# A change to a kernel

A Trainium2 kernel in raw Bass. Each change is traced through the code before it is run; then its result is given, and at the end why.

## The inputs

From the reference program:

~~~python
kernel_name = 'mk_xattn_ffn_d1_seqx_r2_5c1a54'
~~~

The reference program's inputs, by name, type and shape:

~~~text
x: float32 [2, 1024, 2048]
ctx_4096: float32 [2, 2048, 2048]
L0_xattn_x1_scale: float32 [1]
L0_xattn_x1_zp: float32 [1]
L0_xattn_x2_scale: float32 [1]
L0_xattn_x2_zp: float32 [1]
L0_ffn_w_gate: float32 [1024, 2048]
L0_ffn_s_wgate: float32 [1024]
L0_ffn_w_up: float32 [1024, 2048]
L0_ffn_s_wup: float32 [1024]
L0_ffn_w_down: float32 [2048, 1024]
L0_ffn_s_wdown: float32 [2048]
L0_ffn_inv_gate: float32 [2048]
L0_ffn_inv_up: float32 [2048]
L0_ffn_inv_inter: float32 [1024]
~~~

## The kernel

This version passes the check below. Parts that the changes do not touch are left out, as marked.

~~~python
import concourse.bass as bass
from concourse import mybir
from contextlib import ExitStack
EPS = 1e-5
QUANT_FLOOR = 1e-8
INV_QMAX = 1.0 / 127.0
LIMIT = 10.0
CENTRE = 128.0
EXPONENT = 0x7F800000
def build(nc, x, ctx_t, params, w_gu, sw_gu, w_dn, sw_dn, inv_gate, inv_up, inv_inter, out):
    fp32, fp16, bf16 = mybir.dt.float32, mybir.dt.float16, mybir.dt.bfloat16
    u8, i8, u32 = mybir.dt.uint8, mybir.dt.int8, mybir.dt.uint32
    ALU, ACT, AX = mybir.AluOpType, mybir.ActivationFunctionType, mybir.AxisListType
    B, M, D = x.shape
    I = inv_inter.shape[0]
    P = 128
    NT = B * M // P
    KT = D // P
    KI = I // P
    CW = 512
    NCH = D // CW
    KB = 1024
    G1 = NT * NCH
    QUADS = B * NCH * 4
    S2, S3 = G1, 2 * G1
    x_f = x.rearrange("b m d -> (b m) d")
    out_f = out.rearrange("b m d -> (b m) d")
    x2_d = nc.dram_tensor("x2_scratch", (NT * P, D), fp32).ap()
    qi_d = nc.dram_tensor("qi_scratch", (NT * P, I), fp16).ap()
    with ExitStack() as stack:
        base = (nc.sbuf_base + 63) // 64 * 64
        def at(name, kb, shape, dt):
            return nc.alloc_sbuf_tensor_at(name, shape, dt, offset=base + int(kb * KB))
        def sem(name):
            return stack.enter_context(nc.semaphore(name))
        def unit_kb(u):
            return 8 * u
        raw = at("w_raw", 0, [P, 17, 4 * CW], fp32)
        wsl = at("w_slots", 0, [P, 17, 2, 4, CW], fp16)
        c0, c1, st0 = 136, 152, 168
        ctx_s = [at(f"ctx_slot{i}", kb, [P, KT, CW], fp16) for i, kb in enumerate((c0, c1, unit_kb(9), unit_kb(11)))]
        st_kb = (st0, unit_kb(15), unit_kb(16))
        stage = [at(f"ctx_stage{i}", kb, [P, 4, CW], fp32) for i, kb in enumerate(st_kb)]
        xa_kb = [unit_kb(u) for u in (14, 5, 6, 7)]
        xb_kb = [unit_kb(u) for u in range(4)]
        X = [at(f"x_tile{m}", kb, [P, D], fp32)
             for m, kb in enumerate(xa_kb + xb_kb + xa_kb + list(st_kb) + xa_kb[:1])]
        q1_kb = (unit_kb(13), 176, unit_kb(8), unit_kb(8) + 4, 180, unit_kb(13) + 4, unit_kb(4), unit_kb(4) + 4)
        q1T = [at(f"q1T{m}", q1_kb[m % 8 if m < 12 else (4, 5, 0, 1)[m - 12]], [P, KT, P], fp16) for m in range(NT)]
        xq = at("x_q16", 184, [P, D], fp16)
        xi8 = at("x_i8", 188, [P, D], i8)
        cu8 = at("ctx_u8", 190, [P, 2, 4, CW], u8)
        acc = at("ctx_colacc", 194, [P, 4, CW], fp16)
        colb = at("col_bias", 198, [P, 4, CW], fp32)
# ... lines 55 to 60 stand in the diff
        hb = at("h_bf16", 184, [P, D], bf16)
        q8 = at("q_i8", 188, [P, D], i8)
        swgu_b = at("gate_up_scales_b", 190, [P, 4, CW], fp32)
        gu = at("gate_and_up", 198, [P, 2, CW], fp32)
        inter = [at("inter_even", 202, [P, I], bf16), at("inter_odd", 204, [P, I], bf16)]
        qi16 = [at("qi_f16_even", 202, [P, I], fp16), at("qi_f16_odd", 204, [P, I], fp16)]
        junk_early = at("abs_junk_early", 190, [P, 4 * CW], u8)
        junk_late = at("abs_junk_late", 176, [P, 4 * CW], u8)
        junk_down = at("abs_junk_down", 184, [P, 4 * CW], u8)
        bufB = at("xs_up", unit_kb(16), [P, D], fp32)
        swd_b = at("down_scales_b", c0, [P, NCH, CW], fp32)
        qiT = [at(f"qiT{s}", (c0 + 8 if s < 4 else c1 - 8) + 2 * s, [P, KI, P], fp16) for s in range(8)]
        X2 = [at(f"x2_tile{s}", unit_kb(8 + s), [P, D], fp32) for s in range(8)]
        tmp = at("down_tmp", 180, [P, 2, CW], fp32)
        ones = at("ones", 206, [P, P], fp16)
        eye = at("identity", 206.25, [P, P], fp16)
        smalls = at("small_operands", 206.5, [P, 340], fp32)
# ... lines 78 to 85 left out
        mv1, mv2 = small(2 * NT), small(4)
        a1, b1 = small(NT), small(NT)
        a2, b2 = small(2), small(2)
        rowsum, rterm = small(NT), small(NT)
        ptmp, pneg, nhalf = small(1), small(1), small(1)
        qp = small(4)
        s12, is1, is2 = small(1), small(1), small(1)
# ... lines 93 to 101 left out
        ps = stack.enter_context(nc.psum_tensor("ps", [P, 8, CW], fp32))
        params_in, scalars_ready, setup, const_ready = sem("params_in"), sem("scalars_ready"), sem("setup"), sem("const_ready")
        x_loaded = [sem(f"x_loaded{i}") for i in range(8)]
        x2_stored = [sem(f"x2_stored{i}") for i in range(8)]
        q1t_ready = [sem(f"q1t_ready{i}") for i in range(4)]
# ... lines 107 to 112 stand in the diff
        pe_done, evac_done, adj_done = sem("pe_done"), sem("evac_done"), sem("adj_done")
        pool_chain = sem("pool_chain")
        w_loaded = [sem(f"w_loaded{i}") for i in range(24)]
        abs_done, wmax_ready = sem("abs_done"), sem("wmax_ready")
        scale_step, wsc_ready, hi_done, lo_done = sem("scale_step"), sem("wsc_ready"), sem("hi_done"), sem("lo_done")
        swgu_in, swd_in, sw_scaled = sem("swgu_in"), sem("swd_in"), sem("sw_scaled")
        invg_in, invu_in, invi_in = sem("invg_in"), sem("invu_in"), sem("invi_in")
        x2_loaded, hb_ready = sem("x2_loaded"), sem("hb_ready")
        xs_ready = [sem("xsg_ready"), sem("xsu_ready")]
        q_step, q8_written, q8_cast = sem("q_step"), sem("q8_written"), sem("q8_cast")
        q16_ready = [sem("qg16_ready"), sem("qu16_ready")]
        qT_ready = [[sem(f"q{n}T_ready{s}") for s in range(2)] for n in "gu"]
        silu_done, inter_step, rterm_ready = sem("silu_done"), sem("inter_step"), sem("rterm_ready")
        qi16_ready = sem("qi16_ready")
        qi_stored = [sem("qi_stored0"), sem("qi_stored1")]
        qiT_ready = [sem(f"qiT_ready{s}") for s in range(8)]
        x2r_loaded = [sem(f"x2r_loaded{s}") for s in range(8)]
        down_ready, res_done = sem("down_ready"), sem("res_done")
        out_stored = [sem(f"out_stored{s}") for s in range(8)]
        groups = [(b * 4 + g % 4, g // 4) for b in range(3) for g in range(16)]
        groups += [(12, c) for c in range(NCH)] + [(13 + g % 3, g // 3) for g in range(12)]
        chunk_of = [c + NCH * (m // 8) for m, c in groups]
        tile_end = [max(g for g in range(G1) if groups[g][0] == m) + 1 for m in range(NT)]
        chunk_end = [max(g for g in range(G1) if chunk_of[g] == j) + 1 for j in range(B * NCH)]
        turn_at = {-1: 0, 0: 1, 1: 2, 2: 3}
        turned = list(turn_at.values())
        by_dma = [m for m in range(NT) if m not in turned]
        order2 = [(0, 0), (0, 1), (1, 0), (1, 1), (0, 2), (1, 2), (0, 3), (1, 3)]
        order2 += [(t, p) for t in range(2, NT - 2) for p in range(4)]
        order2 += [(t, p) for half in range(2) for t in (NT - 2, NT - 1) for p in (2 * half, 2 * half + 1)]
# ... lines 143 to 148 left out
        tile_end3 = [max(i for i in range(G1) if order3[i][0] == t) + 1 for t in range(NT)]
# ... lines 150 to 157 left out
            q8_order += [("g", t + 1), ("u", t + 1), ("i", t)]
        q8_order += [("g", NT - 2), ("u", NT - 2), ("g", NT - 1), ("i", NT - 3), ("u", NT - 1), ("i", NT - 2), ("i", NT - 1)]
        q8_at = {job: n for n, job in enumerate(q8_order)}
# ... lines 161 to 171 stand in the diff
            return 4 * p + g + 1 if p < 4 else 2 * (p - 4) + g
        def unit(p, g):
            return (raw_unit(p, g) - 1) % 17
# ... lines 175 to 177 left out
            return granule_no(p, granules(p) - 1) + 1
        block = stack.enter_context(nc.Block())
        @block.sync
# ... lines 181 to 193 stand in the diff
                if m >= 8:
                    sp.wait_ge(pe_done, tile_end[(0, 1, 2, 3, 4, 5, 8, 9)[m - 8]])
                n = by_dma.index(m)
                sp.dma_start_transpose(q1T[m][:, :, :], xq[:, :]).then_inc(q1t_ready[n % 4], 16)
            def store_x2(m):
                sp.wait_ge(adj_done, tile_end[m])
                sp.dma_start(x2_d[m * P:(m + 1) * P, :], X[m][:, :]).then_inc(x2_stored[m % 8], 16)
            def load_w(p, g):
# ... lines 202 to 221 stand in the diff
            def store_qi(t):
                sp.wait_ge(qi16_ready, t + 1)
                sp.dma_start(qi_d[t * P:(t + 1) * P, :], qi16[t % 2][:, :]).then_inc(qi_stored[t % 2], 16)
            def fetch_qi(t):
# ... lines 226 to 228 left out
                else:
                    sp.wait_ge(pe_done, S3 + tile_end3[t - 8])
                sp.dma_start_transpose(qiT[t % 8][:, :, :], qi_d[t * P:(t + 1) * P, :]).then_inc(qiT_ready[t % 8], 16)
            def fetch_x2(t):
                if t < 8:
                    sp.wait_ge(pe_done, S2 + at2[NT - 1, 2 + t // 4] + 1)
# ... lines 235 to 241 stand in the diff
                transpose_x(4 + m)
                store_x2(m)
            for m in range(8, 12):
                load_x(m)
            for m in range(8, 12):
                transpose_x(m)
            for m in range(4, 8):
                store_x2(m)
            for m in range(12, 15):
                load_x(m)
            sp.wait_ge(pe_done, max(tile_end[6], tile_end[7]))
# ... lines 253 to 258 left out
            store_x2(8)
            load_x(15)
            store_x2(9)
            transpose_x(14)
            store_x2(10)
            store_x2(11)
            sp.wait_ge(pe_done, max(tile_end[10], tile_end[11]))
# ... lines 266 to 270 left out
            store_x2(12)
            load_x2(0)
            sp.dma_start(invg_b[:, :], inv_gate.partition_broadcast(P)).then_inc(invg_in, 16)
            sp.wait_ge(pe_done, chunk_end[5])
            sp.dma_start(invu_b[:, :], inv_up.partition_broadcast(P)).then_inc(invu_in, 16)
# ... lines 276 to 296 stand in the diff
            load_x2(2)
            sp.wait_ge(abs_done, 16)
            sp.dma_start(invi_b[:, :], inv_inter.partition_broadcast(P)).then_inc(invi_in, 16)
# ... lines 300 to 302 left out
            load_x2(3)
            for t in range(2, NT - 2):
                store_qi(t - 1)
                transpose_q(0, t + 1)
                load_x2(t + 2)
# ... lines 308 to 311 left out
            sp.dma_start(swd_b.rearrange("p a b -> p (a b)"), sw_dn.partition_broadcast(P)).then_inc(swd_in, 16)
            transpose_q(1, NT - 1)
            sp.wait_ge(pe_done, S2 + at2[NT - 1, 0] + 1)
# ... lines 315 to 318 left out
            sp.wait_ge(pe_done, S2 + at2[NT - 1, 1] + 1)
# ... lines 320 to 344 left out
                sp.wait_ge(out_stored[s], 32)
            sp.wait_ge(out_stored[7], 16 + 16 * NCH)
        @block.scalar
# ... lines 348 to 368 stand in the diff
                                     scale=a1[:, m:m + 1]).then_inc(x_quantised, 1)
                act.wait_ge(x_quantised, m + 1)
                if m - 1 in turned:
                    act.wait_ge(pe_turned, 2 * turned.index(m - 1) + 2)
                elif m >= 1:
# ... lines 374 to 385 stand in the diff
                    act.wait_ge(adj_done, chunk_end[j - 4])
                nc.scalar.activation(colb[:, j % 4, :], ps[:, 7, :], ACT.Identity, bias=0.0,
                                     scale=cbs[:, 0:1]).then_inc(colbias_ready, 1)
            def w_abs(p, g):
                n = granule_no(p, g)
                act.wait_ge(w_loaded[n], 16)
# ... lines 392 to 398 stand in the diff
                    act.wait_ge(xs_ready[1], NT)
                if n:
                    act.wait_ge(abs_done, n)
# ... lines 402 to 404 left out
            def w_hi(p, g):
# ... lines 406 to 409 left out
                elif n == 32:
                    act.wait_ge(q8_written, q8_at["u", NT - 1] + 1)
                hi = wsl[:, u, 0, :, :].rearrange("p a b -> p (a b)")
                for a in range(2):
                    if n:
                        act.wait_ge(lo_done, n - 1)
                    nc.scalar.activation(hi[:, a * 2 * CW:(a + 1) * 2 * CW], raw[:, raw_unit(p, g), a * 2 * CW:(a + 1) * 2 * CW],
                                         ACT.Identity, bias=0.0, scale=wsc[:, p:p + 1]).then_inc(hi_done, 1)
            def h_bf16(t):
                act.wait_ge(ln_ready, NT + t + 1)
                if t == 0:
# ... lines 421 to 428 stand in the diff
                act.wait_ge(q8_written, n + 1)
                if which == 1:
                    act.wait_ge(qT_ready[0][t % 2], 16 * (t // 2 + 1))
                elif t >= 1:
                    act.wait_ge(qT_ready[1][(t - 1) % 2], 16 * ((t - 1) // 2 + 1))
                else:
                    act.wait_ge(pe_done, tile_end[12])
                nc.scalar.activation(q16[:, :], q8[:, :], ACT.Copy).then_inc(q16_ready[which], 1)
                act.wait_ge(q16_ready[which], t + 1)
                act.sem_inc(q8_cast, 1)
            def silu(t, half):
                act.wait_ge(evac_done, S2 + evac_at2[t, 2 * half] + 1)
                nc.scalar.activation(gu[:, 0, :], gu[:, 0, :], ACT.Silu).then_inc(silu_done, 1)
            def cast_qi(t):
                act.wait_ge(q8_written, q8_at["i", t] + 1)
# ... lines 444 to 469 stand in the diff
                    quantise_x(quantise_at[g])
                if g in (37, 38, 40, 42):
                    w_abs(0, {37: 0, 38: 1, 40: 2, 42: 3}[g])
# ... lines 473 to 479 left out
                if g == 57:
                    h_bf16(0)
                if g == 60:
# ... lines 483 to 493 stand in the diff
            w_abs(3, 0)
            for g in range(4):
# ... lines 496 to 502 left out
            h_bf16(2)
            silu(0, 1)
            cast_q(0, 2)
            cast_qi(0)
            silu(1, 1)
            cast_q(1, 2)
            cast_qi(1)
            for t in range(2, NT - 2):
                h_bf16(t + 1)
                silu(t, 0)
                cast_q(0, t + 1)
                silu(t, 1)
                cast_q(1, t + 1)
                if t == NT - 3:
                    h_bf16(NT - 1)
                    cast_q(0, NT - 1)
                cast_qi(t)
            silu(NT - 2, 0)
            cast_q(1, NT - 1)
# ... lines 522 to 541 left out
        def _(pool):
            steps = [0]
            def link(ins):
# ... lines 545 to 550 stand in the diff
            link(nc.gpsimd.memset(nhalf, -0.5))
            def ln1_scalars(m):
                pool.wait_ge(mv_ready, m + 1)
                mean, var = mv1[:, 2 * m:2 * m + 1], mv1[:, 2 * m + 1:2 * m + 2]
                link(nc.gpsimd.tensor_scalar(ptmp, var, EPS, 1.0, ALU.add, ALU.mult))
                link(nc.gpsimd.tensor_tensor(ptmp, ptmp, nhalf, ALU.pow))
                link(nc.gpsimd.tensor_scalar(a1[:, m:m + 1], ptmp, is1[:, 0:1], 1.0, ALU.mult, ALU.mult))
                link(nc.gpsimd.tensor_tensor(pneg, mean, a1[:, m:m + 1], ALU.mult))
                nc.gpsimd.tensor_scalar(b1[:, m:m + 1], pneg, -1.0, z1c[:, 0:1], ALU.mult, ALU.add).then_inc(ln_ready, 1)
            def ln2_scalars(t):
                s = t % 2
                pool.wait_ge(mv_ready, NT + t + 1)
                pool.wait_ge(ln_ready, NT + t)
                mean, var = mv2[:, 2 * s:2 * s + 1], mv2[:, 2 * s + 1:2 * s + 2]
                link(nc.gpsimd.tensor_scalar(ptmp, var, EPS, 1.0, ALU.add, ALU.mult))
                link(nc.gpsimd.tensor_tensor(a2[:, s:s + 1], ptmp, nhalf, ALU.pow))
                link(nc.gpsimd.tensor_tensor(pneg, mean, a2[:, s:s + 1], ALU.mult))
                nc.gpsimd.tensor_scalar(b2[:, s:s + 1], pneg, -1.0, 0.0, ALU.mult, ALU.add).then_inc(ln_ready, 1)
            def smooth_gate(t):
                pool.wait_ge(hb_ready, t + 1)
                if t == 0:
                    pool.wait_ge(invg_in, 16)
                nc.gpsimd.tensor_tensor(bufA[:, :], hb[:, :], invg_b[:, :], ALU.mult).then_inc(xs_ready[0], 1)
            def smooth_up(t):
                if t == 0:
                    pool.wait_ge(invu_in, 16)
                if t <= 2:
                    pool.wait_ge(q8_written, q8_at["g", t] + 1)
                else:
                    pool.wait_ge(q8_written, q8_at["u", t - 1] + 1)
                if t == 3:
                    pool.wait_ge(lo_done, 32)
                dst = bufA if t <= 2 else bufB
                nc.gpsimd.tensor_tensor(dst[:, :], hb[:, :], invu_b[:, :], ALU.mult).then_inc(xs_ready[1], 1)
            def adjust(g):
                (m, c), j = groups[g], chunk_of[g]
                pool.wait_ge(evac_done, g + 1)
# ... lines 588 to 597 stand in the diff
                    ln2_scalars(0)
                if g == 58:
# ... lines 600 to 607 stand in the diff
        @block.vector
        def _(dve):
# ... lines 610 to 614 left out
            dve.wait_ge(params_in, 16)
            nc.vector.tensor_scalar(d12[:, 0:1], qp[:, 1:2], -1.0, CENTRE, ALU.mult, ALU.add)
            nc.vector.tensor_scalar(d12[:, 1:2], qp[:, 3:4], -1.0, CENTRE, ALU.mult, ALU.add)
            nc.vector.tensor_scalar(z1c, qp[:, 1:2], -CENTRE, None, ALU.add)
            nc.vector.reciprocal(is1, qp[:, 0:1])
            nc.vector.reciprocal(is2, qp[:, 2:3])
            link(nc.vector.tensor_tensor(s12, qp[:, 0:1], qp[:, 2:3], ALU.mult), setup, n_setup)
            nc.vector.tensor_tensor(cbs, s12, d12[:, 0:1], ALU.mult)
# ... lines 623 to 639 stand in the diff
                        dve.wait_ge(colsum_done, j)
                    ins = nc.vector.tensor_tensor(acc[:, :, :], ctx_s[j % 4][:, 0:4, :], part, ALU.add)
                else:
                    dve.wait_ge(acc_step, 2 * j + kq - 1)
                    ins = nc.vector.tensor_tensor(acc[:, :, :], acc[:, :, :], part, ALU.add)
                ins.then_inc(acc_ready if kq == 3 else acc_step, 1)
            def row_stats(src, mv, n):
                if n >= 1:
                    dve.wait_ge(mv_ready, n)
                for c in range(NCH):
                    ins = nc.vector.bn_stats(stats[:, 6 * c:6 * c + 6], src[:, c * CW:(c + 1) * CW])
                ins.then_inc(stats_ready, 1)
# ... lines 652 to 664 stand in the diff
                part = X[m][:, c * CW:(c + 1) * CW]
                nc.vector.scalar_tensor_tensor(part, ps[:, bank(g), :], s12[:, 0:1], part,
                                               ALU.mult, ALU.add).then_inc(evac_done, 1)
            def w_scale(p):
                power = wsc[:, p:p + 1]
                dve.wait_ge(abs_done, part_granules(p))
                nc.vector.tensor_reduce(tcol[:, 0:1], wsum[:, p % 2 * 4:p % 2 * 4 + granules(p)], AX.X,
# ... lines 672 to 674 left out
                link(nc.vector.tensor_reduce(tmax, trow, AX.X, ALU.max), scale_step, n_scale)
# ... lines 676 to 679 left out
                link(nc.vector.tensor_reduce(one, tquad[0:1, 0:4], AX.X, ALU.max), scale_step, n_scale)
# ... lines 681 to 683 left out
                link(nc.vector.tensor_scalar(one, one, 8192.0, None, ALU.mult), scale_step, n_scale)
# ... lines 685 to 691 left out
            def sw_scale(p):
                dve.wait_ge(swgu_in if p < 4 else swd_in, 16)
                row = swgu_b[:, p, :] if p < 4 else swd_b[:, p - 4, :]
                nc.vector.tensor_scalar(row, row, wisc[:, p:p + 1], None, ALU.mult).then_inc(sw_scaled, 1)
            def w_lo(p, g):
                n, u = 2 * granule_no(p, g), unit(p, g)
                hi, lo = (wsl[:, u, hl, :, :].rearrange("p a b -> p (a b)") for hl in range(2))
                for a in range(2):
# ... lines 700 to 703 left out
                    nc.vector.scalar_tensor_tensor(lo[:, cols], raw[:, raw_unit(p, g), cols], wsc[:, p:p + 1], hi[:, cols],
                                                   ALU.mult, ALU.subtract).then_inc(lo_done, 1)
            def put_q8(job, dst, src):
# ... lines 707 to 714 left out
                nc.vector.tensor_scalar(dst, src, rq[:, 0:1], None, ALU.mult).then_inc(q8_written, 1)
            def quantise(which, t):
                buf = bufB if which == 1 and t >= 3 else bufA
                scale = sgu[:, t % 3 * 2 + which:t % 3 * 2 + which + 1]
                n = q8_at["gu"[which], t]
                dve.wait_ge(xs_ready[which], t + 1)
                if n:
                    dve.wait_ge(q8_written, n)
                link(nc.vector.tensor_reduce(amax, buf[:, :], AX.X, ALU.max, apply_absolute_value=True), q_step, n_q)
                link(nc.vector.tensor_scalar(amax, amax, INV_QMAX, QUANT_FLOOR, ALU.mult, ALU.max), q_step, n_q)
                if t >= 3:
                    dve.wait_ge(evac_done, S2 + evac_at2[t - 3, 3] + 1)
                nc.vector.tensor_copy(scale, amax)
                put_q8(("gu"[which], t), q8[:, :], buf[:, :])
            def evac_gate(t, half):
                i = at2[t, 2 * half]
                dve.wait_ge(pe_done, S2 + i + 1)
                if i == 0:
                    dve.wait_ge(adj_done, G1)
                dve.wait_ge(sw_scaled, 2 * half + 1)
                nc.vector.scalar_tensor_tensor(gu[:, 0, :], ps[:, bank(S2 + i), :], sgu[:, t % 3 * 2:t % 3 * 2 + 1],
                                               swgu_b[:, 2 * half, :], ALU.mult, ALU.mult).then_inc(evac_done, 1)
            def evac_up(t, half):
                i = at2[t, 2 * half + 1]
                part = inter[t % 2][:, half * CW:(half + 1) * CW]
                dve.wait_ge(pe_done, S2 + i + 1)
                dve.wait_ge(sw_scaled, 2 * half + 2)
                nc.vector.scalar_tensor_tensor(gu[:, 1, :], ps[:, bank(S2 + i), :], sgu[:, t % 3 * 2 + 1:t % 3 * 2 + 2],
                                               swgu_b[:, 2 * half + 1, :], ALU.mult, ALU.mult).then_inc(evac_done, 1)
                dve.wait_ge(evac_done, S2 + evac_at2[t, 2 * half + 1] + 1)
                dve.wait_ge(silu_done, evac_at2[t, 2 * half] // 2 + 1)
                if t >= 2 and half == 0:
                    dve.wait_ge(qi_stored[t % 2], 16 * (t // 2))
                link(nc.vector.tensor_tensor(part, gu[:, 0, :], gu[:, 1, :], ALU.mult), inter_step, n_inter)
                link(nc.vector.tensor_scalar(part, part, LIMIT, -LIMIT, ALU.min, ALU.max), inter_step, n_inter)
            def quant_inter(t):
# ... lines 751 to 754 left out
                link(nc.vector.tensor_tensor(both, inter[t % 2][:, :], invi_b[:, :], ALU.mult), inter_step, n_inter)
                link(nc.vector.tensor_reduce(amax, both, AX.X, ALU.max, apply_absolute_value=True), inter_step, n_inter)
                link(nc.vector.tensor_scalar(amax, amax, INV_QMAX, QUANT_FLOOR, ALU.mult, ALU.max), inter_step, n_inter)
# ... lines 758 to 760 left out
            def down(i):
                t, c = order3[i]
                dve.wait_ge(pe_done, S3 + i + 1)
# ... lines 764 to 768 left out
                nc.vector.scalar_tensor_tensor(tmp[:, i % 2, :], ps[:, bank(S3 + i), :], si[:, t:t + 1], swd_b[:, c, :],
                                               ALU.mult, ALU.mult).then_inc(evac_done, 1)
# ... lines 771 to 773 left out
                nc.vector.scalar_tensor_tensor(part, part, rterm[:, t:t + 1], tmp[:, i % 2, :],
                                               ALU.add, ALU.add).then_inc(res_done, 1)
            for buffer in (tcol, trow, tback):
# ... lines 777 to 798 stand in the diff
                    dve.wait_ge(xq_ready, NT)
                    nc.vector.tensor_scalar(rterm, rowsum, rta[:, 0:1], rtb[:, 0:1], ALU.mult, ALU.add)\
# ... lines 801 to 808 left out
                    w_lo(1, g - 56)
                if g == 57:
# ... lines 811 to 839 stand in the diff
            quant_inter(0)
            evac_gate(1, 1)
            quantise(1, 2)
            evac_up(1, 1)
            quant_inter(1)
            for t in range(2, NT - 2):
                ln2_stats(t + 1)
                evac_gate(t, 0)
                quantise(0, t + 1)
                evac_up(t, 0)
                evac_gate(t, 1)
                quantise(1, t + 1)
                if t == NT - 3:
                    ln2_stats(NT - 1)
                    quantise(0, NT - 1)
                evac_up(t, 1)
                quant_inter(t)
            evac_gate(NT - 2, 0)
            quantise(1, NT - 1)
            evac_up(NT - 2, 0)
            evac_gate(NT - 1, 0)
            evac_up(NT - 1, 0)
# ... lines 862 to 887 left out
        def _(pe):
            def col_sum(j):
# ... lines 890 to 892 left out
                for q in range(4):
                    last = nc.tensor.matmul(ps[:, 7, :], ones[:, :], acc[:, q, :], start=(q == 0), stop=(q == 3))
                last.then_inc(colsum_done, 1)
            def turn(m):
                pe.wait_ge(xq_ready, m + 1)
                for half in range(2):
                    n = 2 * turned.index(m) + half
                    if n >= 2:
                        pe.wait_ge(turned_out, n - 1)
                    bank_half = ps[:, 5 + half, :].bitcast(fp16)
                    for k in range(8):
                        last = nc.tensor.transpose(bank_half[:, k * P:(k + 1) * P],
                                                   xq[:, (8 * half + k) * P:(8 * half + k + 1) * P], eye[:, :])
                    last.then_inc(pe_turned, 1)
            pe.wait_ge(const_ready, 1)
            turn(turn_at[-1])
            for g in range(G1):
                (m, c), j = groups[g], chunk_of[g]
                if m in turned:
                    pe.wait_ge(turned_out, 2 * turned.index(m) + 2)
                else:
                    n = by_dma.index(m)
                    pe.wait_ge(q1t_ready[n % 4], 16 * (n // 4 + 1))
# ... lines 916 to 923 stand in the diff
                        turn(turn_at[g])
                last.then_inc(pe_done, 1)
                if g in colsum_after:
                    col_sum(colsum_after[g])
            for i in range(G1):
# ... lines 929 to 933 left out
                if i in (5, 6):
                    pe.wait_ge(turned_out, 2 * len(turned))
                if i == 7:
                    pe.wait_ge(colbias_ready, B * NCH)
                for k in range(KT):
                    for hl in range(2):
                        last = nc.tensor.matmul(ps[:, bank(S2 + i), :], qT[t % 2][:, which, k, :],
                                                wsl[:, unit(p, k // 4), hl, k % 4, :],
                                                start=(k == 0 and hl == 0), stop=(k == KT - 1 and hl == 1))
                last.then_inc(pe_done, 1)
            for i in range(G1):
# ... lines 945 to 953 left out
                last.then_inc(pe_done, 1)
def kernel(**inputs):
# ... lines 956 to 968 left out
    params = _np.concatenate([given(f"L0_xattn_{n}").reshape(1) for n in ("x1_scale", "x1_zp", "x2_scale", "x2_zp")])
# ... lines 970 to 974 left out
    for name, a in laid_out.items():
        a = _np.ascontiguousarray(a)
        arrays[f"in_{name}"] = a
        args.append(nc.dram_tensor(f"in_{name}", a.shape, _mybir.dt.from_np(a.dtype), kind="ExternalInput").ap())
# ... lines 979 to 982 left out
~~~

## The check

Each version is built for the chip and then run in the instruction-level simulator with its race detector on. The run must end, and the outputs must be finite and agree with the reference within bounds. A version can fail by a data race, a semaphore race, a deadlock, NaN or inf, wrong values, a read of memory that it has not written, or a refusal by the build. The simulator fills memory that was never written with NaN and refuses most reads of bytes that still belong to an earlier tile.

## Change 1, to the kernel above

~~~diff
--- before.py
+++ after.py
@@ -55,6 +55,7 @@
         bufA = at("x2_and_xs", c0, [P, D], fp32)
         invg_b = at("inv_gate_b", c0 + 8, [P, D], fp32)
         invu_b = at("inv_up_b", c1, [P, D], fp32)
+        x2_b = at("x2_second", c1 + 8, [P, D], fp32)
         qT = [at("qT_even", st0, [P, 2, KT, P], fp16), at("qT_odd", c1 + 8, [P, 2, KT, P], fp16)]
         invi_b = at("inv_inter_b", 176, [P, I], fp32)
         q16 = at("q_f16", 180, [P, D], fp16)
@@ -107,6 +108,7 @@
         pe_turned, turned_out = sem("pe_turned"), sem("turned_out")
         c_loaded = [sem(f"c_loaded{i}") for i in range(3)]
         c_quant, c_cast = sem("c_quant"), sem("c_cast")
+        c3_quant, c3_cast = sem("c3_quant"), sem("c3_cast")
         acc_step, acc_ready, colsum_done, colbias_ready = sem("acc_step"), sem("acc_ready"), sem("colsum_done"), sem("colbias_ready")
         mv_ready, stats_ready, ln_ready = sem("mv_ready"), sem("stats_ready"), sem("ln_ready")
         x_quantised, xq_ready = sem("x_quantised"), sem("xq_ready")
@@ -161,11 +163,20 @@
         quad_at = {0: 4, 1: 5, 2: 6, 3: 7, 4: 8, 5: 9, 6: 10, 7: 11, 8: 12, 9: 13, 10: 14, 11: 15,
                    20: 16, 21: 17, 22: 18, 23: 19, 24: 20, 25: 21, 26: 22, 27: 23, 28: 24, 29: 25, 30: 26, 31: 27,
                    32: 28, 33: 29, 34: 30, 35: 31}
-        add_at = {g + 1: q for g, q in quad_at.items()}
-        stats_at = {10: 4, 11: 5, 13: 6, 15: 7, 21: 8, 23: 9, 25: 10, 27: 11, 38: 12, 40: 13, 42: 14, 50: 15}
-        quantise_at = {11: 4, 12: 5, 14: 6, 16: 7, 22: 8, 24: 9, 26: 10, 28: 11, 39: 12, 41: 13, 43: 14, 51: 15}
-        colsum_after = {2: 0, 5: 1, 9: 2, 13: 3, 25: 4, 29: 5, 33: 6, 37: 7}
-        colbias_at = {3: 0, 6: 1, 10: 2, 14: 3, 26: 4, 30: 5, 34: 6, 38: 7}
+        adds_at = {4: (1,), 5: (2,), 6: (3,), 7: (5,), 8: (6,), 9: (7,), 10: (9, 10), 11: (11,), 12: (13,), 13: (14,), 14: (15,)}
+        adds_at.update({g + 1: (q,) for g, q in quad_at.items() if g >= 20})
+        stats_at = {10: 4, 11: 5, 13: 6, 14: 7, 21: 8, 23: 9, 25: 10, 27: 11, 38: 12, 40: 13, 42: 14, 50: 15}
+        quantise_at = {11: 4, 12: 5, 14: 6, 15: 7, 22: 8, 24: 9, 26: 10, 28: 11, 39: 12, 41: 13, 43: 14, 51: 15}
+        colsum_after = {6: 0, 9: 1, 11: 2, 14: 3, 25: 4, 29: 5, 33: 6, 37: 7}
+        colbias_at = {7: 0, 10: 1, 12: 2, 15: 3, 26: 4, 30: 5, 34: 6, 38: 7}
+        adjust_at, bias_step, n = [], {j: g for g, j in colbias_at.items()}, 0
+        for g in range(G1 + 1):
+            first = n
+            while n < G1 and (g == G1 or n < g and n - first < 2 and bias_step[chunk_of[n]] < g):
+                n += 1
+            adjust_at.append(range(first, n))
+        def plain(q):
+            return q + 1 - (q + 1) // 4
         def granules(p):
             return 4 if p < 4 else 2
         def raw_unit(p, g):
@@ -181,13 +192,18 @@
         def _(sp):
             def load_x(m):
                 if 4 <= m < 8:
-                    sp.wait_ge(c_quant, (8, 10, 12, 13)[m - 4])
+                    sp.wait_ge(c_quant, plain((6, 8, 10, 12)[m - 4]))
                 elif 8 <= m < 12:
                     sp.wait_ge(x2_stored[m % 8], 16)
-                elif 12 <= m < 15:
-                    sp.wait_ge(c_quant, (31, 32, 30)[m - 12])
+                elif m == 13:
+                    sp.wait_ge(c3_cast, QUADS // 4)
+                elif m in (12, 14):
+                    sp.wait_ge(c_quant, plain(30 if m == 12 else 29))
                 elif m == 15:
                     sp.wait_ge(x2_stored[0], 32)
+                if m == 0:
+                    sp.dma_start(X[0][:, 0:D // 2], x_f[0:P, 0:D // 2]).then_inc(x_loaded[0], 16)
+                    return
                 sp.dma_start(X[m][:, :], x_f[m * P:(m + 1) * P, :]).then_inc(x_loaded[m % 8], 16)
             def transpose_x(m):
                 sp.wait_ge(xq_ready, m + 1)
@@ -202,20 +218,20 @@
                 src = w_gu[p, g] if p < 4 else w_dn[p - 4, g]
                 sp.dma_start(raw[:, raw_unit(p, g), :], src).then_inc(w_loaded[granule_no(p, g)], 16)
             def load_x2(t):
-                if t == 0:
-                    sp.wait_ge(pe_done, chunk_end[4])
+                if t < 2:
+                    sp.wait_ge(pe_done, chunk_end[4 + t])
                 elif t <= 3:
                     sp.wait_ge(q8_written, q8_at["u", t - 1] + 1)
                 else:
                     sp.wait_ge(q8_written, q8_at["g", t - 1] + 1)
                 sp.wait_ge(x2_stored[t % 8], 16 * (t // 8 + 1))
-                sp.dma_start(bufA[:, :], x2_d[t * P:(t + 1) * P, :]).then_inc(x2_loaded, 16)
+                sp.dma_start((x2_b if t == 1 else bufA)[:, :], x2_d[t * P:(t + 1) * P, :]).then_inc(x2_loaded, 16)
             def transpose_q(which, t):
                 sp.wait_ge(q16_ready[which], t + 1)
                 if t == 0:
                     sp.wait_ge(x2_stored[12 % 8], 32)
                 elif t == 1:
-                    sp.wait_ge(pe_done, chunk_end[5])
+                    sp.wait_ge(hb_ready, 2)
                 else:
                     sp.wait_ge(pe_done, S2 + at2[t - 2, 2 + which] + 1)
                 sp.dma_start_transpose(qT[t % 2][:, which, :, :], q16[:, :]).then_inc(qT_ready[which][t % 2], 16)
@@ -235,7 +251,6 @@
                 else:
                     sp.wait_ge(out_stored[t % 8], 16)
                 sp.dma_start(X2[t % 8][:, :], x2_d[t * P:(t + 1) * P, :]).then_inc(x2r_loaded[t % 8], 16)
-            sp.dma_start(qp[:, :], params.partition_broadcast(P)).then_inc(params_in, 16)
             for m in range(8):
                 load_x(m)
             for m in range(4):
@@ -276,21 +291,21 @@
             sp.wait_ge(colsum_done, B * NCH)
             sp.wait_ge(abs_done, 8)
             sp.dma_start(swgu_b.rearrange("p a b -> p (a b)"), sw_gu.partition_broadcast(P)).then_inc(swgu_in, 16)
+            load_x2(1)
             transpose_q(0, 0)
             sp.wait_ge(pe_done, chunk_end[6])
             load_w(2, 0)
             load_w(2, 1)
-            transpose_q(1, 0)
-            load_x2(1)
             store_x2(13)
             store_x2(14)
+            transpose_q(1, 0)
             sp.wait_ge(pe_done, chunk_end[7])
             load_w(2, 2)
             load_w(2, 3)
             store_x2(15)
             load_w(3, 0)
             transpose_q(0, 1)
-            for m, g in ((15, 1), (13, 2), (14, 3)):
+            for m, g in ((13, 2), (14, 3), (15, 1)):
                 sp.wait_ge(x2_stored[m % 8], 32)
                 load_w(3, g)
             transpose_q(1, 1)
@@ -348,21 +363,29 @@
         def _(act):
             act.preload_act_table(ACT.Silu)
             def load_quad(q):
-                if q >= 3:
-                    act.wait_ge(c_quant, q - 2)
+                if q >= 3 and q % 4 == 2:
+                    act.wait_ge(c3_quant, (q - 3) // 4 + 1)
+                elif q >= 3:
+                    act.wait_ge(c_quant, plain(q - 3))
                 act.dma_start(stage[q % 3].rearrange("p a b -> p (a b)"), ctx_t[q]).then_inc(c_loaded[q % 3], 16)
             def cast_quad(q):
                 j, kq = q // 4, q % 4
-                act.wait_ge(c_quant, q + 1)
-                if q + 3 < QUADS:
-                    load_quad(q + 3)
+                if kq == 3:
+                    act.wait_ge(c_loaded[q % 3], 16 * (q // 3 + 1))
+                    act.wait_ge(c_cast, plain(q - 2))
+                    nc.scalar.activation(cu8[:, q % 2, :, :], stage[q % 3][:, :, :], ACT.Identity, bias=qp[:, 3:4],
+                                         scale=is2[:, 0:1]).then_inc(c3_quant, 1)
+                    return
+                act.wait_ge(c_quant, plain(q))
+                for ahead in ((q + 2, q + 3) if kq == 0 and q else (q + 3,)):
+                    if ahead < QUADS and (kq < 2 or ahead % 4 != 2):
+                        load_quad(ahead)
                 if j >= 4:
                     act.wait_ge(pe_done, chunk_end[j - 4])
                 nc.scalar.activation(ctx_s[j % 4][:, 4 * kq:4 * kq + 4, :], cu8[:, q % 2, :, :], ACT.Copy,
                                      bias=-CENTRE).then_inc(c_cast, 1)
             def quantise_x(m):
                 act.wait_ge(ln_ready, m + 1)
-                act.wait_ge(x_loaded[m % 8], 16 * (m // 8 + 1))
                 if m >= 1:
                     act.wait_ge(xq_ready, m)
                 nc.scalar.activation(xi8[:, :], X[m][:, :], ACT.Identity, bias=b1[:, m:m + 1],
@@ -374,12 +397,6 @@
                     n = by_dma.index(m - 1)
                     act.wait_ge(q1t_ready[n % 4], 16 * (n // 4 + 1))
                 nc.scalar.activation(xq[:, :], xi8[:, :], ACT.Copy, accum_out=rowsum[:, m:m + 1]).then_inc(xq_ready, 1)
-            def turn_out(m):
-                for half in range(2):
-                    n = 2 * turned.index(m) + half
-                    act.wait_ge(pe_turned, n + 1)
-                    nc.scalar.activation(q1T[m][:, 8 * half:8 * half + 8, :].rearrange("p a b -> p (a b)"),
-                                         ps[:, 5 + half, :].bitcast(fp16), ACT.Copy).then_inc(turned_out, 1)
             def col_bias(j):
                 act.wait_ge(colsum_done, j + 1)
                 if j >= 4:
@@ -392,7 +409,7 @@
                 if p >= 2:
                     act.wait_ge(wmax_ready, p - 1)
                 if n == 0:
-                    act.wait_ge(c_cast, QUADS)
+                    act.wait_ge(c_cast, plain(QUADS - 1))
                 elif n == 8:
                     act.wait_ge(pe_done, tile_end[15])
                 elif n == 16:
@@ -421,8 +438,8 @@
                     act.wait_ge(q1t_ready[3], 48)
                 else:
                     act.wait_ge(xs_ready[1], t)
-                act.wait_ge(x2_loaded, 16 * (t + 1))
-                nc.scalar.activation(hb[:, :], bufA[:, :], ACT.Identity, bias=b2[:, t % 2:t % 2 + 1],
+                src = x2_b if t == 1 else bufA
+                nc.scalar.activation(hb[:, :], src[:, :], ACT.Identity, bias=b2[:, t % 2:t % 2 + 1],
                                      scale=a2[:, t % 2:t % 2 + 1]).then_inc(hb_ready, 1)
             def cast_q(which, t):
                 n = q8_at["gu"[which], t]
@@ -444,26 +461,22 @@
                 nc.scalar.activation(qi16[t % 2][:, :], q8[:, 0:I], ACT.Copy).then_inc(qi16_ready, 1)
                 act.wait_ge(qi16_ready, t + 1)
                 act.sem_inc(q8_cast, 1)
+            act.dma_start(X[0][:, D // 2:D], x_f[0:P, D // 2:D]).then_inc(x_loaded[0], 16)
             for q in range(3):
                 load_quad(q)
             act.wait_ge(scalars_ready, 1)
+            quantise_x(0)
             cast_quad(0)
-            quantise_x(0)
             cast_quad(1)
-            turn_out(0)
+            quantise_x(1)
             cast_quad(2)
             cast_quad(3)
-            quantise_x(1)
-            turn_out(1)
+            quantise_x(2)
+            cast_quad(4)
+            quantise_x(3)
             for g in range(G1):
-                if g in quad_at:
+                if g in quad_at and g:
                     cast_quad(quad_at[g])
-                if g == 0:
-                    quantise_x(2)
-                if g == 1:
-                    quantise_x(3)
-                if g in (1, 2):
-                    turn_out(g + 1)
                 if g in colbias_at:
                     col_bias(colbias_at[g])
                 if g in quantise_at:
@@ -483,11 +496,11 @@
                     cast_q(0, 0)
                 if g == 62:
                     cast_q(1, 0)
-            h_bf16(1)
+                    h_bf16(1)
             w_abs(2, 0)
             w_abs(2, 1)
+            cast_q(0, 1)
             w_abs(2, 2)
-            cast_q(0, 1)
             w_abs(2, 3)
             cast_q(1, 1)
             silu(0, 0)
@@ -545,6 +558,7 @@
                 steps[0] += 1
                 ins.then_inc(pool_chain, 1)
                 pool.wait_ge(pool_chain, steps[0])
+            pool.dma_start(qp[:, :], params.partition_broadcast(P)).then_inc(params_in, 16)
             link(nc.gpsimd.memset(ones[:, :], 1.0))
             nc.gpsimd.affine_select(eye[:, :], ones[:, :], [[-1, P]], ALU.is_equal, 0.0, base=0,
                                     channel_multiplier=1).then_inc(const_ready, 1)
@@ -588,10 +602,21 @@
                 pool.wait_ge(colbias_ready, j + 1)
                 part = X[m][:, c * CW:(c + 1) * CW]
                 nc.gpsimd.tensor_tensor(part, part, colb[:, j % 4, :], ALU.add).then_inc(adj_done, 1)
+            def cast_last_quad(j):
+                q = 4 * j + 3
+                pool.wait_ge(c3_quant, j + 1)
+                if j >= 4:
+                    pool.wait_ge(pe_done, chunk_end[j - 4])
+                nc.gpsimd.tensor_scalar(ctx_s[j % 4][:, 12:16, :], cu8[:, q % 2, :, :], -CENTRE, 1.0, ALU.add,
+                                        ALU.mult).then_inc(c3_cast, 1)
             pool.wait_ge(scalars_ready, 1)
-            for m in range(4):
+            for m in range(3):
                 ln1_scalars(m)
+            cast_last_quad(0)
+            ln1_scalars(3)
             for g in range(G1):
+                if quad_at.get(g, 0) % 4 == 3:
+                    cast_last_quad(quad_at[g] // 4)
                 if g in stats_at:
                     ln1_scalars(stats_at[g])
                 if g == 57:
@@ -600,8 +625,14 @@
                     smooth_gate(0)
                 if g == 61:
                     smooth_up(0)
-                adjust(g)
-            for t in range(1, NT):
+                    ln2_scalars(1)
+                for n in adjust_at[g]:
+                    adjust(n)
+            smooth_gate(1)
+            for n in adjust_at[G1]:
+                adjust(n)
+            smooth_up(1)
+            for t in range(2, NT):
                 ln2_scalars(t)
                 smooth_gate(t)
                 smooth_up(t)
@@ -623,17 +654,28 @@
             link(nc.vector.tensor_tensor(rta, s12, d12[:, 1:2], ALU.mult), setup, n_setup)
             link(nc.vector.tensor_scalar(rtb, cbs, d12[:, 1:2], float(D), ALU.mult, ALU.mult), setup, n_setup)
             nc.vector.tensor_copy(rterm[:, 0:1], rtb).then_inc(scalars_ready, 1)
+            def cast_done(q):
+                if q % 4 == 3:
+                    dve.wait_ge(c3_cast, q // 4 + 1)
+                else:
+                    dve.wait_ge(c_cast, plain(q))
             def quant_quad(q):
+                if q % 4 == 3:
+                    return
                 dve.wait_ge(c_loaded[q % 3], 16 * (q // 3 + 1))
                 if q >= 2:
-                    dve.wait_ge(c_cast, q - 1)
+                    cast_done(q - 2)
                 nc.vector.tensor_scalar(cu8[:, q % 2, :, :], stage[q % 3][:, :, :], is2[:, 0:1], qp[:, 3:4],
                                         ALU.mult, ALU.add).then_inc(c_quant, 1)
+            def turn_out(m):
+                for half in range(2):
+                    n = 2 * turned.index(m) + half
+                    dve.wait_ge(pe_turned, n + 1)
+                    nc.vector.tensor_copy(q1T[m][:, 8 * half:8 * half + 8, :].rearrange("p a b -> p (a b)"),
+                                          ps[:, 5 + half, :].bitcast(fp16)).then_inc(turned_out, 1)
             def col_add(q):
                 j, kq = q // 4, q % 4
-                if kq == 0:
-                    return
-                dve.wait_ge(c_cast, q + 1)
+                cast_done(q)
                 part = ctx_s[j % 4][:, 4 * kq:4 * kq + 4, :]
                 if kq == 1:
                     if j >= 1:
@@ -652,13 +694,13 @@
                 dve.wait_ge(stats_ready, n + 1)
                 nc.vector.bn_aggr(mv, stats).then_inc(mv_ready, 1)
             def ln1_stats(m):
-                dve.wait_ge(x_loaded[m % 8], 16 * (m // 8 + 1))
+                dve.wait_ge(x_loaded[m % 8], 16 * (m // 8 + 1 + (m % 8 == 0)))
                 row_stats(X[m], mv1[:, 2 * m:2 * m + 2], m)
             def ln2_stats(t):
                 dve.wait_ge(x2_loaded, 16 * (t + 1))
                 if t >= 2:
                     dve.wait_ge(ln_ready, NT + t - 1)
-                row_stats(bufA, mv2[:, t % 2 * 2:t % 2 * 2 + 2], NT + t)
+                row_stats(x2_b if t == 1 else bufA, mv2[:, t % 2 * 2:t % 2 * 2 + 2], NT + t)
             def evacuate(g):
                 m, c = groups[g]
                 dve.wait_ge(pe_done, g + 1)
@@ -777,22 +819,22 @@
                 nc.vector.memset(buffer, 0.0)
             ln1_stats(0)
             quant_quad(0)
+            ln1_stats(1)
             quant_quad(1)
+            turn_out(0)
             quant_quad(2)
-            ln1_stats(1)
-            quant_quad(3)
-            col_add(1)
             ln1_stats(2)
+            turn_out(1)
             for g in range(G1):
-                if g in add_at:
-                    col_add(add_at[g])
+                for q in adds_at.get(g, ()):
+                    if q % 4:
+                        col_add(q)
+                if g == 0:
+                    ln1_stats(3)
                 if g in quad_at:
                     quant_quad(quad_at[g])
-                if g == 0:
-                    ln1_stats(3)
-                    col_add(2)
-                if g == 1:
-                    col_add(3)
+                if g in (2, 3):
+                    turn_out(g)
                 if g in stats_at:
                     ln1_stats(stats_at[g])
                 if g == 52:
@@ -811,29 +853,30 @@
                     ln2_stats(0)
                 if g == 60:
                     quantise(0, 0)
+                if g == 61:
+                    ln2_stats(1)
                 if g == 62:
                     sw_scale(0)
                     quantise(1, 0)
                 evacuate(g)
             sw_scale(1)
-            ln2_stats(1)
             quantise(0, 1)
+            evac_gate(0, 0)
+            quantise(1, 1)
             w_scale(2)
             sw_scale(2)
-            quantise(1, 1)
-            evac_gate(0, 0)
+            evac_up(0, 0)
             w_lo(2, 0)
             w_lo(2, 1)
-            evac_up(0, 0)
+            evac_gate(1, 0)
             w_lo(2, 2)
             w_lo(2, 3)
-            evac_gate(1, 0)
+            evac_up(1, 0)
             w_scale(3)
             sw_scale(3)
-            evac_up(1, 0)
+            ln2_stats(2)
             for g in range(4):
                 w_lo(3, g)
-            ln2_stats(2)
             evac_gate(0, 1)
             quantise(0, 2)
             evac_up(0, 1)
@@ -916,8 +959,10 @@
                 if bank_free(g):
                     pe.wait_ge(evac_done, bank_free(g))
                 for k in range(KT):
-                    if k % 4 == 0:
-                        pe.wait_ge(c_cast, 4 * j + k // 4 + 1)
+                    if k == 12:
+                        pe.wait_ge(c3_cast, j + 1)
+                    elif k % 4 == 0:
+                        pe.wait_ge(c_cast, 3 * j + k // 4 + 1)
                     last = nc.tensor.matmul(ps[:, bank(g), :], q1T[m][:, k, :], ctx_s[j % 4][:, k, :],
                                             start=(k == 0), stop=(k == KT - 1))
                     if k == 7 and g in turn_at:
~~~

### Trace

1. The diff, hunk by hunk.
 - `x2_b`: 8 KiB at `c1 + 8`, the same bytes as `qT_odd` and the upper half of ctx slot 1.
 - Semaphores `c3_quant` and `c3_cast` are added.
 - Tables: `adds_at`, `stats_at` (tile 7 at 14), `quantise_at` (tile 7 at 15), `colsum_after`, `colbias_at`, `adjust_at`, `plain`.
 - SP: `load_x` waits change, tile 0 is loaded in two halves, `load_x2(1)` goes to `x2_b`, `transpose_q(·,1)` waits on `hb_ready`, and phase 1/2 DMAs are reordered.
 - ACT: the fourth quad of each chunk is quantised here into `cu8`, `turn_out` leaves, the prologue is reordered, and some waits go.
 - Pool: the params DMA, `cast_last_quad` (u8 to fp16), delayed adjusts, `ln2_scalars(1)` early.
 - DVE: `turn_out`, `cast_done`, the new add order, `ln2_stats(1)` at g=61.
 - PE: k=12 waits `c3_cast`.

2. Quad counts. `plain(q)` = q+1-(q+1)//4 counts the quads up to q that DVE quantises: plain(0)=1, plain(2)=3, plain(4)=4, plain(30)=24. Quad 3 uses stage 0 and cu8 slot 1. ACT waits `c_loaded[0]` 32 and `c_cast` plain(1)=2 before writing slot 1. Quad 5 rewrites slot 1 after `cast_done(3)`, which is `c3_cast` 1. Quad 6 reuses stage 0 after `c3_quant` (6-3)//4+1=1. The loads issued ahead are 3, 4, 5, then (6,7), 8, 9, then (10,11), so each quad is loaded exactly once. In the last trips, X[13] takes stage 1 after `c3_cast` 8, covering quad 31. X[12] waits 24 and X[14] waits plain(29)=23. These are consistent.

3. Operands. The Pool `tensor_scalar` reads and writes SBUF only. DVE `turn_out` reads PSUM as fp16, and the Trainium skill's PSUM page allows VectorE reads of any dtype at element alignment. ACT's scale and bias are [P,1] SBUF operands written before `scalars_ready`. Each is legal by the printed lines.

4. Removed `x_loaded` wait in `quantise_x`. `ln_ready` follows `mv_ready`, which follows DVE's `x_loaded` wait. Tile 0 needs 32 and tile 8 needs 48, which matches two half loads plus one load. The path covers the bytes.

5. Does `smooth_gate(1)` overwrite `bufA` while `quantise(1, 0)` still reads it, now that `load_x2(1)` no longer waits? `h_bf16(1)` sits behind `cast_q(1, 0)` on ACT, which waits `q8_written` for ("u",0), and Pool waits `hb_ready` 2. That chain orders it. `x2_b` against ctx slot 1: `load_x2(1)` waits `chunk_end[5]`=58. `x2_b` against `qT_odd`: `transpose_q(·,1)` waits `hb_ready` 2, and that comes after DVE's statistics through `ln_ready`.

6. Prologue order. PE `turn(0)` needs `xq_ready` 1. DVE `turn_out(0)` then gives `turned_out` 2. PE g=0 at k=7 does `turn(1)` with `xq_ready` 2 and `c_cast` 2. ACT `quantise_x(2)` waits `pe_turned` 4, after `cast_quad(3)` has fed Pool's `cast_last_quad(0)`. PE k=12 gets `c3_cast` 1. `quantise_x(3)` waits `pe_turned` 6, which comes from PE g=1. DVE g=2 runs `turn_out(2)` before `evacuate(2)`, and PE g=2 needs `turned_out` 6. The first trips move on.

7. `adjust_at` by hand, with bias steps {0:7, 1:10, 2:12, 3:15}:
 - g=8 gives 0,1 and g=9 gives 2,3.
 - g=10 gives none, because 10<10 is false.
 - g=11 to 14 give 4 through 11.
 - g=15 gives none, because 15<15 is false.
 - g=16 gives 12,13.

 So `adjust(12)`, of group (0,3) and chunk 3, runs at Pool step 16 and waits `colbias_ready` 4.

8. Who needs `adjust(12)`? SP runs `for m in range(4):` with `transpose_x(4 + m)` and then `store_x2(m)`. `store_x2(0)` waits `adj_done` at `tile_end[0]`. Tile 0 owns groups 0, 4, 8 and 12, so the value is 13: `adjust(12)` must have finished. SP's next instruction, `transpose_x(5)`, stands behind that wait on the same queue.

9. Who needs `transpose_x(5)`? On ACT, `quantise_x(6)` has m-1=5, which is not in `turned`=[0,1,2,3]. `by_dma.index(5)` is 1, so ACT waits `q1t_ready[1]` 16 before overwriting `xq`. Only `transpose_x(5)` makes that first increment. `quantise_at` puts `quantise_x(6)` at ACT g=14.

10. Where is the fourth `colbias_ready`? `colbias_at` now has 15: 3, so `col_bias(3)` is at ACT g=15, behind `quantise_x(6)` in ACT's program. In the earlier tables both were at g=14, and the loop tests `if g in colbias_at` ahead of `if g in quantise_at`, so the bias came first. Could the other three `col_bias` calls reach 4? Steps 7, 10 and 12 give exactly 3, and only `col_bias` increments it.

11. The cycle:
 - ACT in `quantise_x(6)` waits `q1t_ready[1]` 16.
 - SP waits `adj_done` 13 in `store_x2(0)`.
 - Pool waits `colbias_ready` 4 in `adjust(12)`.
 - ACT would give that increment only one step later.

 Can other work break it? `adj_done` comes from Pool alone, in order, and SP has no other route to `transpose_x(5)`. Tile 5's own quantisation at g=12 needs only `transpose_x(4)`, which precedes `store_x2(0)`, so execution does arrive at this point. No timing alters the cycle.

12. Remaining places, briefly. `col_add(5)` at g=7 waits `colsum_done` 1, and `col_sum(0)` follows PE g=6 with the add of quad 3 at DVE g=6, so that closes. `col_sum(3)` after PE g=14 takes quad 15's add at DVE g=14, also consistent. `bank` and `bank_free` are left out, and nothing here rests on them.

13. Weighing: steps 2 to 6 show no race or unwritten read. The cycle of step 11 holds on every schedule, through printed lines alone, and is met in the first third of phase 1. The forecast is a hang with ACT, SP and Pool waiting on one another.

Verdict before the run: it deadlocks (chance of passing: 3 in 100).

### Result

The version deadlocked.

~~~text
DeadlockException: Deadlock detected!
simulate(): machine quiescent with 12 timeline(s) still parked — deadlock:
  Core 0: SP waits for PL, PL waits for ACT, ACT waits for SP.
  Core 0: SP is stuck at I-154 (DMACopy, kernel.py:216): adj_done (Sem144) is 12 and must be >= 13. PL I-1527 (TensorTensor, kernel.py:604) would add 1, but PL is stuck at it; 51 more instructions would add to it.
  Core 0: PL is stuck at I-1527 (TensorTensor, kernel.py:604): colbias_ready (Sem136) is 3 and must be >= 4. ACT I-703 (Activation, kernel.py:404) would add 1, but comes 1 instruction after I-701, where ACT is stuck; 4 more instructions would add to it.
  Core 0: ACT is stuck at I-701 (Activation, kernel.py:399): q1t_ready1 (Sem121) is 0 and must be >= 16. SP I-156 (DmaTransposeAnt, kernel.py:213) would add 16, but comes 1 instruction after I-154, where SP is stuck; 2 more in
~~~

## Trying a fix

Steps 9 to 11 of the trace found this cycle. SP's `adj_done` 12 of 13 is `store_x2(0)`, Pool's `colbias_ready` 3 of 4 is `adjust(12)`, and ACT's `q1t_ready1` 0 of 16 is `quantise_x(6)`. The entry `15: 3` in `colbias_at` is at fault; `14: 3` puts the bias first.

~~~diff
--- before.py
+++ after.py
@@ -169,5 +169,5 @@
         quantise_at = {11: 4, 12: 5, 14: 6, 15: 7, 22: 8, 24: 9, 26: 10, 28: 11, 39: 12, 41: 13, 43: 14, 51: 15}
         colsum_after = {6: 0, 9: 1, 11: 2, 14: 3, 25: 4, 29: 5, 33: 6, 37: 7}
-        colbias_at = {7: 0, 10: 1, 12: 2, 15: 3, 26: 4, 30: 5, 34: 6, 38: 7}
+        colbias_at = {7: 0, 10: 1, 12: 2, 14: 3, 26: 4, 30: 5, 34: 6, 38: 7}
         adjust_at, bias_step, n = [], {j: g for g, j in colbias_at.items()}, 0
         for g in range(G1 + 1):
~~~

At ACT g=14 `col_bias(3)` now precedes `quantise_x(6)`. Its `colsum_done` 4 follows PE g=14, and DVE adds quad 15 before `evacuate(14)`, so neither needs the blocked quantisation. `adjust_at` then puts groups 12 and 13 at Pool step 15, which releases `transpose_x(5)` and later `transpose_x(6)`. The remaining risk is a second fault in the reordered phase 1 to phase 2 boundary, where several lines are left out. Chance of passing: 84 in 100.

The patched version failed with a semaphore race.

~~~text
SemaphoreRace: SP (I-252) increments semaphore 182:x2_loaded from 16 to 32 and is not ordered after DVE (I-2501)'s wait for it >= 16, which can be met by SP (I-243) (incremented it to 16) and also by this update: on hardware the wait may pass after either.
~~~

### A second try, on top of the first

The first fault is gone: the run passed the cycle, and a second fault that it hid now shows. DVE's wait for `x2_loaded` >= 16 is in `ln2_stats(0)`. The SP increment to 16 is `load_x2(0)`, and the one from 16 to 32 is `load_x2(1)`. Change 1 moved `load_x2(1)` ahead of both `transpose_q` calls of tile 0, whose `q16_ready` waits had put it behind tile 0's statistics. Its own waits, `chunk_end[5]` and `x2_stored[1]`, prove neither DVE's wait nor the arrival of the first load. The two DMAs may overlap over many engines, so mixed increments could make 16. A repair must order the second load after the first one's 16. An SP wait there does this and keeps the early load into `x2_b`. Later loads stand behind `q8_written`, which follows the previous statistics.

~~~diff
--- before.py
+++ after.py
@@ -292,4 +292,5 @@
             sp.wait_ge(abs_done, 8)
             sp.dma_start(swgu_b.rearrange("p a b -> p (a b)"), sw_gu.partition_broadcast(P)).then_inc(swgu_in, 16)
+            sp.wait_ge(x2_loaded, 16)
             load_x2(1)
             transpose_q(0, 0)
~~~

The increment to 32 is now issued only after SP has seen the full 16 of `load_x2(0)`, hence after every increment that DVE's wait counts. The new wait needs only a load that SP issued earlier on its own queue, so it closes no cycle and changes no count or byte range. What remains is a further fault among the reordered casts and scales of phase 2, some of them behind left-out lines. Chance of passing: 80 in 100.

The patched version passed the check.

The run confirms both repairs together: the cycle is open and the increments of `x2_loaded` are ordered. The version was not run on a chip. Both hunks cure. They give up the one-step delay of the fourth bias and any overlap of `load_x2(0)` with `load_x2(1)`; `transpose_q(0, 0)` needed the first load anyway. The second hunk was never run alone. The second try's "must" is too strict: a `load_x2(1)` ordered after DVE's wait, or counted on a semaphore of its own, would also remove that race.

## Why change 1 failed

The rule is in the code: each engine's instructions follow program order, so a wait may not depend on something behind it in a loop of engines. The same SP loop stood in the passing kernel. There `colbias_at` and `quantise_at` both held step 14, and `col_bias` is tested first.

The second fault has its own rule. An increment that a wait does not count is safe if it is ordered after the wait or after the increments that the wait counts.

A chip would hang on the first fault too: the Trainium skill's hang guide lists unsatisfiable semaphore waits as a cause of hangs.

The trace in hindsight. Steps 7 to 11 hold and decided the first fault. Recounted, `adjust_at` gives 0 to 11 by Pool step 14, nothing at 15, and 12 and 13 at 16; `tile_end[0]` is 13. The first result confirms the cycle, though it prints no Pool steps, and that the run gets past the prologue of step 6. One place went unexamined: the loads for t=0 and t=1 share `x2_loaded`, and `load_x2(1)` no longer follows `transpose_q(1, 0)`. Step 5 ordered the buffers but not the increments, so the "no race" of step 13 went further than steps 2 to 6 had shown, and it was wrong for this semaphore. The hang came first and hid this; the run of the first try showed it, and the patched version orders the second load after the first.

To carry over. When a change moves one producer a step later in an engine's table-driven loop, check which waits in that same loop now stand ahead of it, and follow each through the other queues' program order to see whether it depends on that producer. When a change moves a DMA earlier, check its semaphore as well as its buffer: some order must still hold its increment behind the earlier waits or the increments that they count.
